# A change to a kernel

A Trainium2 kernel in raw Bass. Each change is traced through the code before it is run; then its result is given, and at the end why.

## The inputs

From the reference program:

~~~python
kernel_name = 'mk_cond_seq_d2_seqx_r8_5b48ae'
~~~

The reference program's inputs, by name, type and shape:

~~~text
x: float32 [32, 128, 128]
cond_1024: float32 [32, 128]
mask_BxSxSx11_ik0: int32 [32, 128, 128, 11]
L0_cond_W_mod: float32 [128, 768]
L0_cond_b_mod: float32 [768]
L0_cond_W_qkv: float32 [128, 3072]
L0_cond_W_out: float32 [1024, 128]
L0_cond_b_out: float32 [128]
L0_cond_W1: float32 [128, 512]
L0_cond_b1: float32 [512]
L0_cond_W2: float32 [512, 128]
L0_cond_b2: float32 [128]
L1_cond_W_self: float32 [128, 256]
L1_cond_b_self: float32 [128]
L1_cond_w_bias: float32 [11]
L1_cond_b_bias: float32 []
L1_cond_Wq: float32 [2, 128, 128]
L1_cond_bq: float32 [2, 128]
L1_cond_Wk: float32 [2, 128, 128]
L1_cond_bk: float32 [2, 128]
L1_cond_Wout: float32 [2, 16, 8, 128]
L1_cond_bout: float32 [2, 128]
~~~

## The kernel

This version passes the check below. Parts that the changes do not touch are left out, as marked.

~~~python
import numpy as np
import concourse.bass as bass
from concourse import mybir
from contextlib import ExitStack
B, T, D = 32, 128, 128
PAIRS = B // 2
HEADS, DH = 16, 64
INNER = HEADS * DH
CHUNKS = INNER // 128
MLP = 512
MCH = MLP // 128
EPS = 1e-5
QSCALE = DH ** -0.5
NG = 20
L = 11
GH, GD = 16, 8
GSCALE = float(GD) ** -0.5
NEG = -9000000000000000.0
ROWS = 3
COLS = 6
BM = 2 * NG
ROWCH = B * NG // 128
F32 = mybir.dt.float32
# ... lines 24 to 27 left out
AX = mybir.AxisListType
# ... lines 29 to 34 left out
class Step:
    def __init__(self, half, par):
        self.half, self.par, self.n = half, par, half * 2 + par
def zero_wait(eng, s, value):
    if not isinstance(value, int) or value > 0:
        eng.wait_ge(s, value)
KEPT = 12
def setup_phase(nc, g, a, ctx):
    def sb(name, shape, dt=F32):
        return ctx.enter_context(nc.sbuf_tensor(name, shape, dt))
    def sem(name):
        return ctx.enter_context(nc.semaphore(name))
    cT = sb("cT_sb", [128, B])
    sigT = sb("sigT", [128, B])
    siluT = sb("siluT", [128, B])
# ... lines 50 to 52 left out
    b_gate = sb("b_gate_rows", [B, 128])
    b_out = sb("b_out_rows", [B, 128])
    w_raw = g.early[:, 0:3 * INNER]
    w1_raw = sb("w1_raw", [128, MLP])
    rows = sb("rows_sb", [B, ROWS, 128])
    col_ps = g.bank[0][:, 0:5 * B].rearrange("p (j b) -> p j b", j=5)
    row_ps = g.bank[1][0:B, 0:256].rearrange("p (j f) -> p j f", j=2)
# ... lines 60 to 82 left out
    def sync(sp):
# ... lines 84 to 92 left out
        kept = [(g.w_out[:], a["w_out"].rearrange("(c p) f -> p c f", c=CHUNKS)),
# ... lines 94 to 100 left out
                (g.blockmask[:], a["blockmask"])]
# ... lines 102 to 104 left out
    def gpsimd(pool):
        pool.memset(g.ident[:], 0.0).then_inc(ident_steps, 1)
        pool.wait_ge(ident_steps, 1)
        pool.affine_select(out=g.ident[:], in_=g.ident[:], compare_op=ALU.not_equal, fill=1.0, base=0,
                           pattern=[[-1, 128]], channel_multiplier=1).then_inc(ident_steps, 1)
        small = [(b2T[:], a["b2T"]),
                 (b_gate[:], a["b_mod"][ROW_OF * 128:ROW_OF * 128 + 128].partition_broadcast(B)),
                 (b_out[:], a["b_out"].partition_broadcast(B))]
        for dst, src in small:
            pool.dma_start(dst, src).then_inc(small_loaded, 16)
    def store_rows(pool):
        pool.wait_ge(g.row_steps, ROWS)
        pool.dma_start(g.rows_d, rows[:]).then_inc(rows_stored, 16)
    def wait_rows(sp):
        sp.wait_ge(rows_stored, 16)
    def scalar(act):
        act.wait_ge(cond_loaded, 16)
        act.activation(sigT[:], cT[:], ACT.Exp, scale=-1.0).then_inc(sig_exp, 1)
        for n in ORDER:
            act.wait_ge(wqkv_loaded[n], 16)
            cols = slice(n * SPLIT, (n + 1) * SPLIT)
# ... lines 126 to 129 left out
    def make_silu(dve):
        dve.wait_ge(sig_exp, 1)
        dve.tensor_scalar(sigT[:], sigT[:], 1.0, None, ALU.add).then_inc(silu_steps, 1)
# ... lines 133 to 136 left out
    def save_columns(dve, part):
        dve.wait_ge(cols_ready, 1)
        dve.wait_ge(b_modT_loaded, 16)
        for n, j in list(enumerate(COL_OF))[part]:
            last = dve.tensor_scalar(g.modT[:, :, n], col_ps[:, n, :], b_modT[:, j:j + 1],
                                     float(n in (1, 3)), ALU.add, ALU.add)
# ... lines 143 to 145 left out
    def save_rows(dve):
# ... lines 147 to 150 left out
        dve.tensor_tensor(rows[:, 0, :], row_ps[:, 0, :], b_gate[:], ALU.add).then_inc(g.row_steps, 1)
        dve.tensor_copy(rows[:, 2, :], row_ps[:, 1, :]).then_inc(g.row_steps, 1)
        dve.wait_ge(g.row_steps, 2)
        dve.tensor_tensor(rows[:, 1, :], rows[:, 0, :], b_out[:], ALU.mult).then_inc(g.row_steps, 1)
    def split(dve, k):
        n = ORDER[k]
        cols = slice(n * SPLIT, (n + 1) * SPLIT)
# ... lines 158 to 162 left out
    def split_keys(pool):
        cols = slice(ORDER[1] * SPLIT, (ORDER[1] + 1) * SPLIT)
# ... lines 165 to 170 left out
    def multiply_identity(pe, count):
        for n in range(count):
            pe.matmul(g.bank[2][:, 0:128], g.ident[:], g.ident[:], start=True, stop=True)
# ... lines 174 to 195 left out
def edge_phase(nc, g, ctx):
    def sem(name):
        return ctx.enter_context(nc.semaphore(name))
    TS = T // PAIRS
# ... lines 200 to 211 left out
    MAIN = 16
    REST = NG - MAIN
    LOADS = 1 + ROWCH
    def sums_of(i, which):
        at = bass.ds(i * TS, TS) if not isinstance(i, int) else slice(i * TS, i * TS + TS)
        return g.sums[:, which].rearrange("p (j t) -> p j t", j=CELLS // TS)[:, :, at]
    def load(sp, i):
        toks = bass.ds(i * TS, TS) if not isinstance(i, int) else slice(i * TS, i * TS + TS)
        sp.dma_start(raw[:, 0:BM, :].rearrange("p r l -> p (r l)"),
                     adj_p[i][:, :, 0:NG, :].rearrange("b t m l -> t b (m l)")).then_inc(cells_loaded, 16)
        for c in range(ROWCH):
            dst = raw[:, BM + c * TS:BM + c * TS + TS, :].rearrange("p t l -> p (t l)")
            rows = g.adj[8 * c:8 * c + 8, 0:MAIN, toks, :] if c < 4 else g.adj[:, MAIN:NG, toks, :]
            sp.dma_start(dst, rows.rearrange("b m t l -> b m (t l)")).then_inc(cells_loaded, 16)
    def cast(act, i):
        act.wait_ge(cells_loaded, i * (16 * LOADS) + 16 * LOADS)
        zero_wait(act, labels_summed, i)
        act.activation(val, raw, ACT.Copy).then_inc(cells_cast, 1)
    def sum_cells(dve, i):
        dve.wait_ge(cells_cast, i + 1)
        dve.reduce_sum(sums_of(i, 0), val.rearrange("p (j k) l -> p j k l", k=TS), AX.X).then_inc(cells_summed, 1)
    def weigh(pool, i):
        pool.wait_ge(cells_summed, i + 1)
        pool.tensor_tensor(val, val, g.w_bias[:].unsqueeze(1).broadcast_to([128, CELLS, L]),
                           ALU.mult).then_inc(cells_weighted, 1)
    def sum_labels(dve, i):
        dve.wait_ge(cells_weighted, i + 1)
        dve.reduce_sum(sums_of(i, 1), val.rearrange("p (j k) l -> p j k l", k=TS), AX.X).then_inc(labels_summed, 1)
    def wait_raw_free(sp, i):
        sp.wait_ge(cells_cast, i)
    def turn_sums(pe):
        pe.wait_ge(labels_summed, PAIRS)
        for which in range(2):
            for c in range(ROWCH):
                last = pe.transpose(g.bank[which][:, c * T:c * T + T],
                                    g.sums[:, which, PAIRS * BM + c * T:PAIRS * BM + c * T + T], g.ident[:])
        last.then_inc(sums_turned, 1)
    def make_bias(dve):
        first = slice(0, PAIRS * BM)
        dve.tensor_scalar(off, g.sums[:, 0, first], 0.0, NEG, ALU.is_le, ALU.mult).then_inc(off_made, 1)
        dve.wait_ge(off_made, 1)
        dve.scalar_tensor_tensor(out=off, in0=g.sums[:, 1, first], scalar=g.b_bias[:], in1=off,
                                 op0=ALU.add, op1=ALU.add).then_inc(off_made, 1)
        dve.wait_ge(off_made, 2)
        dve.tensor_copy(g.sums[:, 0, first].rearrange("p (i j k) -> p i j k", i=PAIRS, k=TS),
                        off.rearrange("p (j i k) -> p i j k", i=PAIRS, k=TS)).then_inc(g.edges_made, 1)
    def make_turned_bias(dve):
        first = slice(0, PAIRS * BM)
        by_row = lambda t, m: t.rearrange("p (r m) -> p r m", m=m)
        from_rows = lambda bank: [(by_row(bank[:, 0:4 * T], MAIN), slice(0, MAIN)),
                                  (by_row(bank[:, 4 * T:5 * T], REST), slice(MAIN, NG))]
        dve.wait_ge(g.edges_made, 1)
        dve.wait_ge(sums_turned, 1)
        for src, at in from_rows(g.bank[0]):
            last = dve.tensor_scalar(by_row(off, NG)[:, :, at], src, 0.0, NEG, ALU.is_le, ALU.mult)
        last.then_inc(off_made, 1)
        dve.wait_ge(off_made, 3)
        for src, at in from_rows(g.bank[1]):
            last = dve.scalar_tensor_tensor(out=by_row(g.sums[:, 1, first], NG)[:, :, at], in0=src,
                                            scalar=g.b_bias[:], in1=by_row(off, NG)[:, :, at], op0=ALU.add,
                                            op1=ALU.add)
# ... lines 273 to 276 left out
def attention_phase(nc, g, ctx, setup, ffn, graph, edges):
    def sb(name, shape, dt=F32):
        return ctx.enter_context(nc.sbuf_tensor(name, shape, dt))
    def sem(name):
        return ctx.enter_context(nc.semaphore(name))
# ... lines 282 to 302 left out
    s_ps = [g.bank[n][:].rearrange("p (e j k) -> p e j k", e=2, j=4) for n in range(2)]
    t_ps = [g.bank[2][:, 512 * n:512 * n + 512] for n in range(2)]
    proj_ps = [g.bank[3][:, 512 * n:512 * n + 512] for n in range(2)]
# ... lines 306 to 323 left out
    max_ready = sem("max_ready")
# ... lines 325 to 337 left out
    def task_count(i, k):
        if not isinstance(i, int):
# ... lines 340 to 344 left out
    def wait_bank(eng, i, k):
        zero_wait(eng, proj_saved[k % 2], task_count(i, k) - 1)
    def more(i, k):
        return not isinstance(i, int) or 0 <= i + k < PAIRS
# ... lines 349 to 388 left out
    def gpsimd(pool):
        def add_bias(i):
            pool.wait_ge(residual_loaded, i * 48 + 48)
            pool.tensor_tensor(x_gb[:], x_gb[:], gate_b[:], ALU.add).then_inc(x_gb_ready, 1)
        def rstd_of(i):
            pool.wait_ge(ln_stats_made, i * 4 + 4)
            pool.tensor_tensor(rstd[:], meanvar[:, :, 1], ln_const[:, 0], ALU.add).then_inc(ln_var_eps, 1)
            pool.wait_ge(ln_var_eps, i + 1)
            pool.tensor_tensor(rstd[:], rstd[:], ln_const[:, 1], ALU.pow).then_inc(ln_rstd_made, 1)
        def normalise(i, unit):
            par = unit % 2
            pool.wait_ge(rsum_ready, i * 4 + (unit + 1))
            for grp in range(2):
                heads = slice(4 * grp, 4 * grp + 4)
                pool.tensor_tensor(p[:, par, heads, :], p[:, par, heads, :],
                                   p_rsum[:, par, heads].unsqueeze(2).broadcast_to([128, 4, T]),
                                   ALU.mult).then_inc(p_ready, 1)
        def body(i):
            normalise(i, 1)
            normalise(i, 2)
            if isinstance(i, int) and i == 0:
# ... lines 410 to 439 left out
    def tensor(pe):
# ... lines 441 to 446 left out
        def project_qk(i, k, parts=(None, None)):
            c = (QK0 + QK1).index(k)
            wait_bank(pe, i, k)
            for which in range(2):
                dst = proj_ps[k % 2][:, which * 256:which * 256 + 256]
                cols = slice(which * INNER + c * 128, which * INNER + c * 128 + 128)
# ... lines 453 to 460 left out
        def project_v(i, k, half, b):
            wait_bank(pe, i, k)
            cols = slice(2 * INNER + half * 512, 2 * INNER + half * 512 + 512)
            toks = slice(b * T, b * T + T)
# ... lines 465 to 469 left out
        def scores(i, unit, qk_body, qk_tasks):
            par, half, b = unit % 2, unit // 2 % 2, unit % 2
            for k in qk_tasks[2:]:
                wait_saved(pe, qk_body, k)
            zero_wait(pe, exp_done, i * 32 + (unit - 1) * 8)
            for j in range(4):
                for e in range(2):
                    rows = slice(64 * e, 64 * e + 64)
                    c = 4 * half + j
                    last = pe.matmul(s_ps[par][:, e, j, :], qk[rows, c, 0, b, :], qk[rows, c, 1, b, :],
# ... lines 480 to 488 left out
        def probs_v(i, unit):
            half, b = unit // 2, unit % 2
            if half:
# ... lines 492 to 496 left out
            for j in range(4):
                for e in range(2):
                    head = 8 * half + 2 * j + e
# ... lines 500 to 503 left out
        def project_out(i):
            wait_bank(pe, i, OUT)
            if isinstance(i, int) and i == 1:
                pe.wait_ge(g.kept_loaded, KEPT * 16)
                pe.wait_ge(g.w1_split, 1)
            if not (isinstance(i, int) and i == PAIRS):
                pe.wait_ge(turn_saved[0], i * 8 + 1)
            for b in range(2):
                if isinstance(i, int) and i == PAIRS:
# ... lines 513 to 572 left out
        def last_probs_v(unit):
            half, b = unit // 2, unit % 2
            if half:
# ... lines 576 to 580 left out
            for j in range(4):
                for e in range(2):
                    head = 8 * half + 2 * j + e
# ... lines 584 to 629 left out
    def scalar(act):
# ... lines 631 to 636 left out
        def save_v(i, k, half, b):
            save(i, k, v[:, b, half * 512:half * 512 + 512])
# ... lines 639 to 641 left out
        def exps(i, unit, first, count):
            par = unit % 2
            if first == 0:
                act.wait_ge(max_ready, i * 4 + (unit + 1))
# ... lines 646 to 705 left out
    def vector(dve):
# ... lines 707 to 718 left out
        def modulate(i):
            dve.tensor_copy(shsc[:], g.modT[:, bass.ds(i * 2 + 2, 2), 0:2]
                            if not isinstance(i, int) else g.modT[:, 2 * i + 2:2 * i + 4, 0:2]
# ... lines 722 to 725 left out
            for b in range(2):
                last = dve.tensor_scalar(xT[:, b * T:b * T + T], xT[:, b * T:b * T + T], shsc[:, b, 1:2],
                                         shsc[:, b, 0:1], ALU.mult, ALU.add)
# ... lines 729 to 733 left out
        def row_max(i, unit):
            par = unit % 2
            dve.wait_ge(scores_ready, i * 4 + (unit + 1))
            dve.tensor_reduce(out=neg_max[:, par, :].rearrange("p (e j) -> p e j", e=2), in_=s_ps[par],
                              op=ALU.max, axis=AX.X, negate=True).then_inc(max_ready, 1)
# ... lines 739 to 745 left out
        def save_oT(i, unit):
            half, b = unit // 2, unit % 2
            dve.wait_ge(turn_full[0], i * 8 + (2 * unit + 2))
            dve.tensor_copy(oT[:, b, 4 * half:4 * half + 4, :].rearrange("p c t -> p (c t)"),
                            t_ps[0]).then_inc(turn_saved[0], 1)
        def residual(i):
            flat = lambda t: t[:].rearrange("p b f -> p (b f)")
# ... lines 753 to 755 left out
            dve.tensor_tensor(out, out, flat(gate), ALU.mult).then_inc(gated, 1)
            dve.wait_ge(gated, i)
            dve.tensor_tensor(flat(x1), out, flat(x_gb), ALU.add).then_inc(proj_saved[1], 1)
# ... lines 759 to 797 left out
        def save_last_oT(unit):
            half, b = unit // 2, unit % 2
            dve.wait_ge(turn_full[0], LAST * 8 + WEIGHTED[unit])
            dve.tensor_copy(oT[:, b, 4 * half:4 * half + 4, :].rearrange("p c t -> p (c t)"),
# ... lines 802 to 838 left out
        part["save_columns"](dve, slice(0, 2))
# ... lines 840 to 842 left out
        part["save_columns"](dve, slice(2, 5))
# ... lines 844 to 865 left out
def step_from(s, k):
    return Step(s.half + (s.par + k) // 2, (s.par + k) % 2)
def more(s, k):
    return not isinstance(s.n, int) or 0 <= s.n + k < PAIRS
def at(s, n):
    return isinstance(s.n, int) and s.n == n
def ffn_phase(nc, g, ctx, graph, edges):
    def sb(name, shape, dt=F32):
        return ctx.enter_context(nc.sbuf_tensor(name, shape, dt))
    def sem(name):
        return ctx.enter_context(nc.semaphore(name))
# ... lines 877 to 879 left out
    x_res = sb("f_x_res", [128, 2, 2, D])
    x2 = sb("f_x2", [128, 2, 2, D])
# ... lines 882 to 895 left out
    hid_ps = [g.bank[n][:].rearrange("p (c t) -> p c t", c=MCH) for n in range(2)]
    first_turn_ps, next_turn_ps = g.bank[0][:, 0:2 * T], g.bank[2][:, 0:2 * T]
    back_ps = g.bank[2][:, 512:512 + 2 * D]
    out_ps = [g.bank[3][:, 512 * n:512 * n + 2 * T] for n in range(2)]
    x_loaded, res_loaded = sems("f_x_loaded"), sems("f_res_loaded")
# ... lines 901 to 929 left out
    def turn_ps(s):
        return first_turn_ps if at(s, 0) else next_turn_ps
    def sync(sp, store_last_x1=None, first=False):
        def load_x(s):
            sp.dma_start(x_in[:, s.par], g.x1_p[s.n]).then_inc(x_loaded[s.par], 16)
        def body(s):
            if more(s, 4):
                sp.wait_ge(xhat_ready, step_from(s, 2).n * 2 + 2)
                if at(step_from(s, 4), PAIRS - 1):
# ... lines 939 to 949 left out
    def gpsimd(pool, part=None):
        def load_res(s):
            pool.dma_start(x_res[:, s.par], g.x1_p[s.n]).then_inc(res_loaded[s.par], 16)
        def rstd_of(s):
            pool.wait_ge(meanvar_made, s.n * 2 + 2)
            pool.tensor_tensor(rstd[:], meanvar[:, :, 1], ln_const[:, 0], ALU.add).then_inc(var_eps, 1)
            pool.wait_ge(var_eps, s.n + 1)
            pool.tensor_tensor(rstd[:], rstd[:], ln_const[:, 1], ALU.pow).then_inc(rstd_made, 1)
        def store(s):
            pool.wait_ge(x2_ready, s.n + 1)
            pool.dma_start(g.x2_p[s.n], x2[:, s.par]).then_inc(x2_stored[s.par], 16)
        def body(s):
            if more(s, 2) and not at(s, -1):
                rstd_of(step_from(s, 2))
            if more(s, -2):
                store(step_from(s, -2))
                if more(s, 0):
                    if at(s, PAIRS - 1):
# ... lines 968 to 982 left out
    def tensor(pe, first=False):
        def turn(s):
            pe.wait_ge(xhat_ready, s.n * 2 + 2)
            zero_wait(pe, modulated, s.n)
# ... lines 987 to 989 left out
        def hidden(s, first):
            if first == 0:
                pe.wait_ge(xT_split, s.n * 2 + 2)
            for c in range(first, first + 2):
                dst, cols = hid_ps[s.par][:, c, :], slice(c * 128, c * 128 + 128)
# ... lines 995 to 998 left out
        def output(s):
            pe.wait_ge(gelu_done, s.n * 4 + 4)
            zero_wait(pe, gated, s.n - 1)
# ... lines 1002 to 1005 left out
        def turn_back(s):
            pe.wait_ge(gated, s.n + 1)
            zero_wait(pe, x2_ready, s.n)
# ... lines 1009 to 1011 left out
        def body(s):
# ... lines 1013 to 1018 left out
            if at(s, PAIRS):
# ... lines 1020 to 1039 left out
    def scalar(act, first=False):
# ... lines 1041 to 1045 left out
        def modulate(s):
            act.wait_ge(mod_cols_ready, s.n + 1)
            act.wait_ge(turned, s.n + 1)
            zero_wait(act, xT_split, s.n * 2)
# ... lines 1050 to 1053 left out
        def gate(s):
            act.wait_ge(gate_cols_ready, s.n + 1)
            act.wait_ge(out_full, s.n + 1)
            zero_wait(act, turned_back, s.n)
# ... lines 1058 to 1061 left out
        def body(s):
# ... lines 1063 to 1068 left out
            if at(s, PAIRS - 1):
# ... lines 1070 to 1076 left out
    def vector(dve, part=None):
        def moments(s):
            dve.wait_ge(x_loaded[s.par], s.half * 16 + 16)
# ... lines 1080 to 1090 left out
        def copy_cols(dst, s, ready):
            at = bass.ds(s.n * 2, 2) if not isinstance(s.n, int) else slice(2 * s.n, 2 * s.n + 2)
            dve.tensor_copy(dst[:, s.par], g.modT[:, at, :]).then_inc(ready, 1)
        def split(s):
            flat = xT[:].rearrange("p b t -> p (b t)")
            dve.wait_ge(modulated, s.n + 1)
            zero_wait(dve, hid_full, s.n * 2)
            dve.tensor_copy(xT_hi[:], flat).then_inc(xT_split, 1)
            dve.wait_ge(xT_split, s.n * 2 + 1)
            dve.tensor_tensor(xT_lo[:], flat, xT_hi[:].bitcast(F32), ALU.subtract).then_inc(xT_split, 1)
        def residual(s):
            flat = lambda t: t[:, s.par].rearrange("p b f -> p (b f)")
            dve.wait_ge(res_loaded[s.par], s.half * 16 + 16)
            zero_wait(dve, x2_stored[s.par], s.half * 16)
            dve.wait_ge(turned_back, s.n + 1)
            dve.tensor_tensor(flat(x2), back_ps, flat(x_res), ALU.add).then_inc(x2_ready, 1)
# ... lines 1107 to 1113 stand in the diff
            if more(s, 1) and not at(s, -1):
                copy_cols(mod_cols, step_from(s, 1), mod_cols_ready)
            if more(s, -1):
                copy_cols(gate_cols, step_from(s, -1), gate_cols_ready)
            if more(s, -2):
                residual(step_from(s, -2))
            if more(s, 1):
                split(step_from(s, 1))
            if more(s, -2):
# ... lines 1123 to 1128 stand in the diff
        if part == "normalise":
            normalise(Step(0, 0))
            copy_cols(mod_cols, Step(0, 0), mod_cols_ready)
            moments(Step(0, 1))
            return
        if part == "split":
            split(Step(0, 0))
            normalise(Step(0, 1))
            return
        run_bodies(dve, body, graph.parts["self_first"])
# ... lines 1139 to 1145 left out
def graph_phase(nc, g, ctx, edges):
    def sb(name, shape, dt=F32):
        return ctx.enter_context(nc.sbuf_tensor(name, shape, dt))
    def sem(name):
        return ctx.enter_context(nc.semaphore(name))
    def sems(name):
        return [sem(f"{name}{n}") for n in range(2)]
    HC = 128 // NG
    KC = HC * NG
    GCH = -(-GH // HC)
    HM = GH * NG
    GW = GD + 1
# ... lines 1158 to 1164 stand in the diff
    xT = sb("g_xT", [128, 2 * T])
    selfT = sb("g_selfT", [128, 2, T])
    q_bias = sb("g_q_bias", [128, 2])
# ... lines 1168 to 1174 stand in the diff
    w_max = sb("g_w_max", [128, 2, 2 * GH])
    wT = sb("g_wT", [KC, 2, GCH, T])
    r_sum = sb("g_r_sum", [128, 2, 2, GH])
# ... lines 1178 to 1185 stand in the diff
    vo_ps = g.bank[3][:, 512:1024]
    v_ps = vo_ps[0:KC, 0:2 * GH * GD].rearrange("p (d h v) -> p d h v", d=2, h=GH)
# ... lines 1188 to 1194 stand in the diff
    self_full, self_saved = sem("g_self_full"), sem("g_self_saved")
    selfT_full, selfT_saved = sem("g_selfT_full"), sem("g_selfT_saved")
    q_full, q_saved = sem("g_q_full"), sem("g_q_saved")
    k_full, k_saved = sem("g_k_full"), sem("g_k_saved")
    v_full, v_saved = sem("g_v_full"), sem("g_v_saved")
    b_gouts_added = sem("g_b_gouts_added")
    k_block_ready = sem("g_k_block_ready")
    aff_full = sem("g_aff_full")
    biased = sem("g_biased")
    max_ready = sem("g_max_ready")
    shifted = sem("g_shifted")
    exp_done = sem("g_exp_done")
    wT_full = sems("g_wT_full")
    wT_saved = sems("g_wT_saved")
    out_full = sem("g_out_full")
    r_sum_ready = sem("g_r_sum_ready")
# ... lines 1211 to 1216 stand in the diff
        for n in range(-1, 4):
            body(Step(n // 2, n % 2))
        with eng.Fori(2, PAIRS // 2 - 2) as r:
            body(Step(r, 0))
            body(Step(r, 1))
        for n in range(PAIRS - 4, PAIRS + 1):
            body(Step(n // 2, n % 2))
    def unit_count(s, b):
        return s.n * 2 + (b + 1)
    zero = Step(0, 0)
    first_step = Step(-1, 0)
    def bias_at(s, b):
        at = s.n * BM + b * NG
        return slice(at, at + NG) if isinstance(s.n, int) else bass.ds(at, NG)
    def mask_values(pool):
# ... lines 1232 to 1234 left out
        for c in range(GCH):
            heads = min(HC, GH - c * HC)
            part = v_mask[:, c * HC:c * HC + heads, :]
            for base, mult, step_h in ((0, 1, -NG), (NG - 1, -1, NG)):
                pool.affine_select(out=part, in_=part, compare_op=ALU.is_ge, fill=0.0, base=base,
                                   pattern=[[step_h, heads], [0, GD]], channel_multiplier=mult
# ... lines 1241 to 1243 left out
    def set_constants(dve):
        dve.wait_ge(g.kept_loaded, KEPT * 16)
        dve.wait_ge(mask_steps, 1 + 2 * GCH)
        for n in range(2):
            for b in range(2):
                dve.tensor_copy(v_block[:, n, b, :, :, GD],
                                v_mask[:, :, 0].unsqueeze(1).broadcast_to([KC, 2, GH]))
        dve.tensor_scalar(q_bias[:], g.gqk_b[:, 0:2], GSCALE, None, ALU.mult)
        dve.tensor_tensor(b_gsum[:], g.b_gout[:, 0:D], g.b_gout[:, D:2 * D], ALU.add).then_inc(b_gouts_added, 1)
        dve.wait_ge(b_gouts_added, 1)
        dve.tensor_tensor(b_gsum[:], b_gsum[:], g.b_self[:], ALU.add).then_inc(consts_set, 1)
    def sync(sp):
# ... lines 1256 to 1259 left out
        def load_res(s):
            sp.dma_start(x_res[:, s.par], g.x2_p[s.n]).then_inc(res_loaded[s.par], 16)
        def store(s):
            sp.wait_ge(y_ready, s.n + 1)
            sp.dma_start(g.out_p[s.n], y[:, s.par]).then_inc(y_stored[s.par], 16)
# ... lines 1265 to 1275 left out
            load(Step(0, n))
        for n in range(2):
            load_res(Step(0, n))
        for n in range(2):
            sp.wait_ge(g.x2_stored[n], PAIRS // 2 * 16)
        body(first_step)
        run_bodies(sp, body)
        for n in range(2):
            sp.wait_ge(y_stored[n], PAIRS // 2 * 16)
    def gpsimd(pool):
# ... lines 1286 to 1301 stand in the diff
            pool.tensor_tensor(self_b[:, s.par], self_nat[:, s.par],
                               b_gsum[:].unsqueeze(1).broadcast_to([128, 2, D]), ALU.add).then_inc(self_b_ready, 1)
        def body(s):
            if more(s, -1):
# ... lines 1306 to 1311 stand in the diff
        pool.wait_ge(consts_set, 1)
        body(first_step)
        run_bodies(pool, body)
    def tensor(pe, part=None):
        def turn_x(s):
            pe.wait_ge(x_loaded[s.par], s.half * 16 + 16)
            zero_wait(pe, selfT_saved, s.n)
            for b in range(2):
                last = pe.transpose(turns_ps[:, b * T:b * T + T], x_in[:, s.par, b, :], g.ident[:])
            last.then_inc(xT_full, 1)
        def self_features(s):
            pe.wait_ge(xT_saved, s.n + 1)
            zero_wait(pe, q_saved, s.n)
            for b in range(2):
                last = pe.matmul(turns_ps[:, b * D:b * D + D], xT[:, b * T:b * T + T], g.w_self[:, 0, :],
                                 start=True, stop=True)
            last.then_inc(self_full, 1)
        def turn_self(s):
            pe.wait_ge(self_saved, s.n + 1)
            for b in range(2):
                last = pe.transpose(turns_ps[:, b * T:b * T + T], self_nat[:, s.par, b, :], g.ident[:])
            last.then_inc(selfT_full, 1)
        def keys(s):
            pe.wait_ge(selfT_saved, s.n + 1)
            zero_wait(pe, wT_saved[0], unit_count(step_from(s, -2), 1))
            for d in range(2):
                last = pe.matmul(k_ps[:, d * BM:d * BM + BM], g.gqk_w[:, 2 + d, :],
                                 selfT[:, :, 0:NG], start=True, stop=True)
            last.then_inc(k_full, 1)
        def queries(s):
            if more(s, 1):
                pe.wait_ge(xT_saved, s.n + 2)
            for d in range(2):
                last = pe.matmul(turns_ps[:, d * 2 * T:d * 2 * T + 2 * T], g.gqk_w[:, d, :],
                                 selfT[:].rearrange("p b t -> p (b t)"), start=True, stop=True)
            last.then_inc(q_full, 1)
        def values(s, b):
            pe.wait_ge(kv6_ready, s.n + 1)
            zero_wait(pe, o_ready, unit_count(s, b) - 1)
            pe.matmul(v_ps.rearrange("p d h v -> p (d h v)"), kvT6[:, s.par, b].rearrange("p h m -> p (h m)"),
                      g.gout_w[:].rearrange("p d v -> p (d v)"), start=True, stop=True).then_inc(v_full, 1)
        def affinity(s, b):
            if b == 0:
                pe.wait_ge(q_saved, s.n + 1)
# ... lines 1356 to 1363 stand in the diff
            if b == 0 and more(s, 1):
                pe.wait_ge(k_saved, s.n + 2)
            for d in range(2):
                zero_wait(pe, wT_saved[d], unit_count(s, b) - 1)
                flat = w[:, b, d].rearrange("p h m -> p (h m)")
                for c in range(GCH):
                    rows = min(KC, HM - c * KC)
                    last = pe.transpose(wT_ps[d][0:rows, c * T:c * T + T], flat[:, c * KC:c * KC + rows],
                                        g.ident[:])
                last.then_inc(wT_full[d], 1)
        def weights_v(s, b):
            pe.wait_ge(v_saved, unit_count(s, b))
            for d in range(2):
                pe.wait_ge(wT_saved[d], unit_count(s, b))
                for c in range(GCH):
                    rows = min(KC, HM - c * KC)
                    heads = slice(c * HC, c * HC + rows // NG)
                    last = pe.matmul(out_ps[:, d, heads, :].rearrange("p h v -> p (h v)"),
                                     wT[0:rows, d, c, :],
                                     v_block[0:rows, s.par, b, d, heads, :].rearrange("p h v -> p (h v)"),
                                     start=True, stop=True)
            last.then_inc(out_full, 1)
        def body(s):
# ... lines 1387 to 1392 left out
            if second and not at(s, -2):
# ... lines 1394 to 1396 left out
            if second and not at(s, -2):
# ... lines 1398 to 1411 left out
        if part == "turn":
            turn_x(zero)
            return
        if part == "features":
            self_features(zero)
            return
        turn_self(zero)
# ... lines 1419 to 1422 left out
    def scalar(act, first=False):
        def save_xT(s):
            act.wait_ge(xT_full, s.n + 1)
            act.activation(xT[:], turns_ps[:, 0:2 * T], ACT.Copy).then_inc(xT_saved, 1)
        def save_selfT(s):
            act.wait_ge(selfT_full, s.n + 1)
            zero_wait(act, kv6_ready, s.n)
            act.activation(selfT[:].rearrange("p b t -> p (b t)"), turns_ps[:, 0:2 * T], ACT.Identity,
                           bias=g.b_selfT[:]).then_inc(selfT_saved, 1)
        def copy_keys(s):
            act.wait_ge(selfT_saved, s.n + 1)
            zero_wait(act, v_full, unit_count(step_from(s, -2), 1))
            act.activation(kvT6[:, s.par], selfT[:, :, 0:NG].unsqueeze(2).broadcast_to([128, 2, HC, NG]),
                           ACT.Copy).then_inc(kv6_ready, 1)
        def save_q(s):
            act.wait_ge(q_full, s.n + 1)
            for d in range(2):
                last = act.activation(qT[:, d].rearrange("p b t -> p (b t)"), turns_ps[:, d * 2 * T:d * 2 * T + 2 * T],
                                      ACT.Identity, bias=q_bias[:, d:d + 1], scale=GSCALE)
            last.then_inc(q_saved, 1)
        def save_k(s):
            zero_wait(act, k_block_ready, s.n * 2)
            act.wait_ge(k_full, s.n + 1)
            for d in range(2):
# ... lines 1447 to 1452 stand in the diff
            act.activation(flat, flat, ACT.Exp).then_inc(exp_done, 1)
        def save_wT(s, b):
            for d in range(2):
                act.wait_ge(wT_full[d], unit_count(s, b))
                full_rows = HM // KC
                act.activation(wT[:, d, 0:full_rows, :].rearrange("p c t -> p (c t)"),
                               wT_ps[d][0:KC, 0:full_rows * T], ACT.Copy)
                rest = HM - full_rows * KC
                act.activation(wT[0:rest, d, full_rows, :], wT_ps[d][0:rest, full_rows * T:GCH * T],
                               ACT.Copy).then_inc(wT_saved[d], 1)
        def body(s):
            here, nxt, second = more(s, 0), more(s, 1), more(s, 2)
# ... lines 1465 to 1470 stand in the diff
                save_wT(s, 1)
            if more(s, 3):
                save_xT(step_from(s, 3))
            if nxt:
                weights(step_from(s, 1), 0)
            if second:
                save_k(step_from(s, 2))
                save_q(step_from(s, 2))
                copy_keys(step_from(s, 2))
        if first:
            save_xT(zero)
            return
        save_selfT(zero)
        act.wait_ge(consts_set, 1)
# ... lines 1485 to 1502 stand in the diff
            dve.wait_ge(v_full, unit_count(s, b))
            dve.tensor_tensor(v_block[:, s.par, b, :, :, 0:GD], v_ps,
# ... lines 1505 to 1521 stand in the diff
            dve.reciprocal(r_sum[:, b], out_ps[:, :, :, GD]).then_inc(r_sum_ready, 1)
        def save_out(s, b):
            dve.wait_ge(r_sum_ready, unit_count(s, b))
# ... lines 1525 to 1537 stand in the diff
                add_bias(s, 1)
            if more(s, -1):
                invert_sums(step_from(s, -1), 1)
                save_out(step_from(s, -1), 1)
            if here:
                row_max(s, 1)
                save_v(s, 0)
                shift_scores(s, 1)
            if second and not at(s, -2):
                save_self(step_from(s, 2))
            if nxt:
                add_bias(step_from(s, 1), 0)
            if here:
                invert_sums(s, 0)
                save_out(s, 0)
            if nxt:
                row_max(step_from(s, 1), 0)
            if here:
# ... lines 1556 to 1567 stand in the diff
            return
        dve.wait_ge(g.edges_made, 2)
        body(first_step)
        run_bodies(dve, body)
    return Programs(sync=sync, gpsimd=gpsimd, tensor=tensor, scalar=scalar, vector=vector, mask_values=mask_values,
                    set_constants=set_constants,
                    turn_first=lambda pe: tensor(pe, "turn"), features_first=lambda pe: tensor(pe, "features"),
                    save_first=lambda act: scalar(act, True), self_first=lambda dve: vector(dve, True))
def build(nc, a):
    with ExitStack() as ctx:
        def sb(name, shape, dt=F32):
            return ctx.enter_context(nc.sbuf_tensor(name, shape, dt))
        g = Kept()
        g.rows_d = nc.dram_tensor("rows_scratch", (B, ROWS, D), F32, kind="Internal").ap()
        x1_d = nc.dram_tensor("x1_scratch", (B, T, D), F32, kind="Internal").ap()
        x2_d = nc.dram_tensor("x2_scratch", (B, T, D), F32, kind="Internal").ap()
# ... lines 1584 to 1586 left out
        g.rows_p = g.rows_d.rearrange("(i b) r f -> i b r f", b=2)
        g.adj = a["mask"]
        g.ident = sb("ident", [128, 128])
        g.modT = sb("modT", [128, B, COLS])
        g.wq_hi = sb("w_qkv_hi", [128, 3 * INNER], F32R)
        g.wq_lo = sb("w_qkv_lo", [128, 3 * INNER], F32R)
        g.w_out = sb("w_out_sb", [128, CHUNKS, D])
        g.w1_hi = sb("w1_hi", [128, MLP], F32R)
        g.w1_lo = sb("w1_lo", [128, MLP], F32R)
        g.b1T = sb("b1T_sb", [128, MCH])
# ... lines 1597 to 1604 stand in the diff
        g.gout_w = sb("gout_w", [128, 2, GH * GD])
# ... lines 1606 to 1612 stand in the diff
        g.w1_split = ctx.enter_context(nc.semaphore("w1_split"))
        g.x1_stored = ctx.enter_context(nc.semaphore("x1_stored"))
        g.x2_stored = [ctx.enter_context(nc.semaphore(f"x2_stored{n}")) for n in range(2)]
        g.early = sb("early", [128, 3 * INNER])
        g.sums = sb("edge_sums", [128, 2, PAIRS * BM + ROWCH * T])
        g.edges_made = ctx.enter_context(nc.semaphore("edges_made"))
        g.wide = sb("wide", [128, CHUNKS * 2 * 2 * T])
        g.bank = [ctx.enter_context(nc.psum_tensor(f"banks{n}", [128, 1024], F32)) for n in range(4)]
        setup = setup_phase(nc, g, a, ctx)
        edges = edge_phase(nc, g, ctx)
        graph = graph_phase(nc, g, ctx, edges)
        ffn = ffn_phase(nc, g, ctx, graph, edges)
        attention = attention_phase(nc, g, ctx, setup, ffn, graph, edges)
# ... lines 1626 to 1651 left out
def kernel(**inputs):
    import numpy as _np
# ... lines 1654 to 1657 left out
    t = {k: _np.asarray(v) for k, v in inputs.items()}
    gqk = _np.stack([t["L1_cond_Wq"][0], t["L1_cond_Wq"][1], t["L1_cond_Wk"][0], t["L1_cond_Wk"][1]])
    gb = _np.stack([t["L1_cond_bq"][0], t["L1_cond_bq"][1], t["L1_cond_bk"][0], t["L1_cond_bk"][1]])
    laid = {
        "x": t["x"], "cT": t["cond_1024"].T, "mask": t["mask_BxSxSx11_ik0"],
        "w_mod": t["L0_cond_W_mod"], "b_mod": t["L0_cond_b_mod"],
        "b_modT": t["L0_cond_b_mod"].reshape(6, D).T,
        "w_qkv": t["L0_cond_W_qkv"], "w_out": t["L0_cond_W_out"], "b_out": t["L0_cond_b_out"],
        "w1": t["L0_cond_W1"], "b1T": t["L0_cond_b1"].reshape(MCH, 128).T,
        "w2": t["L0_cond_W2"], "b2T": t["L0_cond_b2"].reshape(D, 1),
        "w_selfT": t["L1_cond_W_self"].T, "b_self": t["L1_cond_b_self"],
        "w_bias": t["L1_cond_w_bias"], "b_bias": t["L1_cond_b_bias"].reshape(1),
# ... lines 1670 to 1676 stand in the diff
        value = _np.ascontiguousarray(value)
        arrays[f"in_{name}"] = value
        ap = nc.dram_tensor(f"in_{name}", value.shape, _mybir.dt.from_np(value.dtype), kind="ExternalInput").ap()
        a[name] = ap
    a["out"] = nc.dram_tensor("out_0", (B, T, D), F32, kind="ExternalOutput").ap()
    build(nc, a)
    r = _run(nc, [arrays], core_ids=[0])
    return r.results[0]["out_0"]
~~~

## The check

Each version is built for the chip and then run in the instruction-level simulator with its race detector on. The run must end, and the outputs must be finite and agree with the reference within bounds. A version can fail by a data race, a semaphore race, a deadlock, NaN or inf, wrong values, a read of memory that it has not written, or a refusal by the build. The simulator fills memory that was never written with NaN and refuses most reads of bytes that still belong to an earlier tile. The race detector takes semaphore waits and drains, with what follows from them, as order. Queue order serves between TensorE's matmuls and transposes, except in the row-tile case below; on another engine it does not order a compute instruction's write after an earlier compute instruction's read, whatever the distance. It also counts as data races, when nothing orders them, two engines on one PSUM bank and 32-partition quadrant, reads included; two matmuls from different row tiles of one tiling mode into one bank and quadrant; and two Pool instructions in which different Q7 cores both read or both write the same 16 partitions, the cores being counted from each operand's start partition. A wait on an engine's compute instruction covers its earlier compute instructions. Most reads of SBUF or PSUM bytes last written under another tensor's name are refused, padding included.

## Change 1, to the kernel above

~~~diff
--- before.py
+++ after.py
@@ -1107,7 +1107,11 @@
         def sum_rows(s):
             at = bass.ds(s.n * 2, 2) if not isinstance(s.n, int) else slice(2 * s.n, 2 * s.n + 2)
             dve.wait_ge(x2_ready, s.n + 1)
-            dve.reduce_sum(g.row_sums[:, at], x2[:, s.par], AX.X).then_inc(g.rows_summed, 1)
+            dve.reduce_sum(g.nonzero[:, at], x2[:, s.par], AX.X).then_inc(g.rows_summed, 1)
+        def test_rows(s):
+            at = bass.ds(s.n * 2, 2) if not isinstance(s.n, int) else slice(2 * s.n, 2 * s.n + 2)
+            dve.wait_ge(g.rows_summed, s.n + 1)
+            dve.tensor_scalar(g.nonzero[:, at], g.nonzero[:, at], 0.0, None, ALU.not_equal).then_inc(g.rows_tested, 1)
         def body(s):
             if more(s, 2) and not at(s, -1):
                 moments(step_from(s, 2))
@@ -1123,6 +1127,8 @@
                 sum_rows(step_from(s, -2))
             if more(s, 2):
                 normalise(step_from(s, 2))
+            if more(s, -2):
+                test_rows(step_from(s, -2))
         if part == "moments":
             moments(Step(0, 0))
             return
@@ -1158,7 +1164,6 @@
     x_in = sb("g_x_in", [128, 2, 2, D])
     x_res = sb("g_x_res", [128, 2, 2, D])
     q_row = sb("g_q_row", [128, 2, 2, D])
-    nonzero = sb("g_nonzero", [128, 2])
     self_nat = sb("g_self", [128, 2, 2, D])
     self_b = sb("g_self_b", [128, 2, 2, D])
     b_gsum = sb("g_b_sum", [128, D])
@@ -1168,7 +1173,8 @@
     qT = sb("g_qT", [128, 2, 2, T])
     kT = sb("g_kT", [128, 2, 2, NG])
     kvT6 = sb("g_kvT6", [128, 2, 2, HC, NG])
-    k_block = sb("g_k_block", [128, 2, 2, 2, GH, NG])
+    HALF = GH // 2
+    k_block = sb("g_k_block", [128, 2, 2, 2, HALF, NG])
     v_mask = sb("g_v_mask", [KC, GH, GD])
     v_block = sb("g_v_block", [KC, 2, 2, 2, GH, GW])
     w = sb("g_w", [128, 2, 2, GH, NG])
@@ -1178,8 +1184,8 @@
     o = sb("g_o", [128, 2, 2, 2, GH * GD])
     o_sum = sb("g_o_sum", [128, 2, D])
     y = sb("g_y", [128, 2, 2, D])
-    aff_ps = [g.bank[n][:].rearrange("p (d c) -> p d c", d=2)[:, :, 0:HM]
-              .rearrange("p d (h m) -> p d h m", h=GH) for n in range(2)]
+    aff_ps = [g.bank[n][:].rearrange("p (s c) -> p s c", s=2)[:, :, 0:HM]
+              .rearrange("p s (d h m) -> p s d h m", d=2, h=GH // 2) for n in range(2)]
     wT_ps = [g.bank[2][:, 512 * n:512 * n + GCH * T] for n in range(2)]
     k_ps = g.bank[2][:, GCH * T:GCH * T + 2 * BM]
     turns_ps = g.bank[3][:, 0:512]
@@ -1188,7 +1194,6 @@
     out_ps = vo_ps[:, 0:2 * GH * GW].rearrange("p (d h v) -> p d h v", d=2, h=GH)
     x_loaded, res_loaded, q_row_loaded = sems("g_x_loaded"), sems("g_res_loaded"), sems("g_q_row_loaded")
     y_stored = sems("g_y_stored")
-    nonzero_ready = sem("g_nonzero_ready")
     self_b_ready = sem("g_self_b_ready")
     kv6_ready = sem("g_kv6_ready")
     xT_full, xT_saved = sem("g_xT_full"), sem("g_xT_saved")
@@ -1211,6 +1216,7 @@
     o_ready = sem("g_o_ready")
     o_added = sem("g_o_added")
     y_ready = sem("g_y_ready")
+    rectified = sem("g_rectified")
     consts_set = sem("g_consts_set")
     mask_steps = sem("g_mask_steps")
     def run_bodies(eng, body):
@@ -1286,16 +1292,22 @@
         def block_keys(s, b):
             if b == 0:
                 pool.wait_ge(k_saved, s.n + 1)
-            pool.tensor_tensor(k_block[:, s.par, b], g.blockmask[:].rearrange("p (h m) -> p h m", h=GH).unsqueeze(1)
-                               .broadcast_to([128, 2, GH, NG]),
-                               kT[:, :, b, :].unsqueeze(2).broadcast_to([128, 2, GH, NG]),
+            pool.tensor_tensor(k_block[:, s.par, b], g.blockmask[:].rearrange("p (h m) -> p h m", h=HALF).unsqueeze(1)
+                               .broadcast_to([128, 2, HALF, NG]),
+                               kT[:, :, b, :].unsqueeze(2).broadcast_to([128, 2, HALF, NG]),
                                ALU.mult).then_inc(k_block_ready, 1)
         def sum_outputs(s):
             pool.wait_ge(o_ready, unit_count(s, 1))
+            zero_wait(pool, y_ready, s.n)
             pool.tensor_tensor(o_sum[:], o[:, s.par, :, 0, :], o[:, s.par, :, 1, :],
                                ALU.add).then_inc(o_added, 1)
             pool.wait_ge(o_added, s.n * 2 + 1)
             pool.tensor_tensor(o_sum[:], o_sum[:], self_b[:, s.par], ALU.add).then_inc(o_added, 1)
+        def finish(s):
+            pool.wait_ge(rectified, s.n + 1)
+            pool.wait_ge(res_loaded[s.par], s.half * 16 + 16)
+            zero_wait(pool, y_stored[s.par], s.half * 16)
+            pool.tensor_tensor(y[:, s.par], o_sum[:], x_res[:, s.par], ALU.add).then_inc(y_ready, 1)
         def add_output_bias(s):
             zero_wait(pool, o_added, s.n * 2 - 2)
             pool.wait_ge(self_saved, s.n + 1)
@@ -1306,6 +1318,8 @@
                 sum_outputs(step_from(s, -1))
             if more(s, 1):
                 add_output_bias(step_from(s, 1))
+            if more(s, -1):
+                finish(step_from(s, -1))
             if more(s, 2):
                 block_keys(step_from(s, 2), 0)
                 block_keys(step_from(s, 2), 1)
@@ -1356,8 +1370,10 @@
             pe.wait_ge(k_block_ready, unit_count(s, b))
             zero_wait(pe, shifted, unit_count(s, b) - 2)
             for d in range(2):
-                last = pe.matmul(aff_ps[b][:, d].rearrange("p h m -> p (h m)"), qT[:, d, b, :],
-                                 k_block[:, s.par, b, d].rearrange("p h m -> p (h m)"), start=True, stop=True)
+                for half in range(2):
+                    rows = slice(64 * half, 64 * half + 64)
+                    last = pe.matmul(aff_ps[b][:, half, d].rearrange("p h m -> p (h m)"), qT[rows, d, b, :],
+                                     k_block[rows, s.par, b, d].rearrange("p h m -> p (h m)"), start=True, stop=True)
             last.then_inc(aff_full, 1)
         def turn_w(s, b):
             pe.wait_ge(exp_done, unit_count(s, b))
@@ -1447,6 +1463,9 @@
                 last = act.activation(kT[:, d].rearrange("p b m -> p (b m)"), k_ps[:, d * BM:d * BM + BM],
                                       ACT.Identity, bias=g.gqk_b[:, 2 + d:3 + d])
             last.then_inc(k_saved, 1)
+        def rectify(s):
+            act.wait_ge(o_added, s.n * 2 + 2)
+            act.activation(o_sum[:], o_sum[:], ACT.Relu).then_inc(rectified, 1)
         def weights(s, b):
             act.wait_ge(shifted, unit_count(s, b))
             flat = w[:, b].rearrange("p d h m -> p (d h m)")
@@ -1465,6 +1484,8 @@
             if here:
                 save_wT(s, 0)
                 weights(s, 1)
+            if more(s, -1):
+                rectify(step_from(s, -1))
             if second and not at(s, -2):
                 save_selfT(step_from(s, 2))
             if here:
@@ -1485,18 +1506,17 @@
         body(first_step)
         run_bodies(act, body)
     def vector(dve, first=False):
-        def find_nonzero(s):
-            at = bass.ds(s.n * 2, 2) if not isinstance(s.n, int) else slice(2 * s.n, 2 * s.n + 2)
-            dve.wait_ge(g.rows_summed, s.n + 1)
-            dve.tensor_scalar(nonzero[:], g.row_sums[:, at], 0.0, None, ALU.not_equal).then_inc(nonzero_ready, 1)
+        def nonzero_row(s, b):
+            at = s.n * 2 + b
+            return g.nonzero[:, at:at + 1] if isinstance(at, int) else g.nonzero[:, bass.ds(at, 1)]
         def save_self(s):
-            dve.wait_ge(nonzero_ready, s.n + 1)
+            dve.wait_ge(g.rows_tested, s.n + 1)
             dve.wait_ge(q_row_loaded[s.par], s.half * 16 + 16)
             zero_wait(dve, self_b_ready, s.n - 1)
             dve.wait_ge(self_full, s.n + 1)
             for b in range(2):
                 last = dve.scalar_tensor_tensor(out=self_nat[:, s.par, b, :], in0=q_row[:, s.par, b, :],
-                                                scalar=nonzero[:, b:b + 1], in1=turns_ps[:, b * D:b * D + D],
+                                                scalar=nonzero_row(s, b), in1=turns_ps[:, b * D:b * D + D],
                                                 op0=ALU.mult, op1=ALU.add)
             last.then_inc(self_saved, 1)
         def save_v(s, b):
@@ -1505,17 +1525,21 @@
                               v_mask[:].unsqueeze(1).broadcast_to([KC, 2, GH, GD]), ALU.mult).then_inc(v_saved, 1)
         def add_bias(s, b):
             dve.wait_ge(aff_full, unit_count(s, b))
-            dve.tensor_tensor(aff_ps[b], aff_ps[b],
-                              g.sums[:, :, bias_at(s, b)].unsqueeze(2)
-                              .broadcast_to([128, 2, GH, NG]),
-                              ALU.add).then_inc(biased, 1)
-        by_head = lambda t: t.rearrange("p (d h) -> p d h", d=2)
+            for half in range(2):
+                last = dve.tensor_tensor(aff_ps[b][:, half], aff_ps[b][:, half],
+                                         g.sums[:, :, bias_at(s, b)].unsqueeze(2)
+                                         .broadcast_to([128, 2, HALF, NG]), ALU.add)
+            last.then_inc(biased, 1)
+        by_head = lambda t: t.rearrange("p (s h) -> p s h", s=2)
+        by_half = lambda t: t.rearrange("p s d h m -> p s (d h) m")
         def row_max(s, b):
             dve.wait_ge(biased, unit_count(s, b))
-            dve.reduce_max(by_head(w_max[:, b]), aff_ps[b], AX.X).then_inc(max_ready, 1)
+            dve.reduce_max(by_head(w_max[:, b]), by_half(aff_ps[b]), AX.X).then_inc(max_ready, 1)
         def shift_scores(s, b):
             dve.wait_ge(max_ready, unit_count(s, b))
-            dve.tensor_tensor(w[:, b], aff_ps[b], by_head(w_max[:, b]).unsqueeze(3).broadcast_to([128, 2, GH, NG]),
+            dve.tensor_tensor(w[:, b].rearrange("p d (s h) m -> p s d (h m)", s=2),
+                              aff_ps[b].rearrange("p s d h m -> p s d (h m)"),
+                              w_max[:, b].unsqueeze(2).broadcast_to([128, 2 * GH, NG]),
                               ALU.subtract).then_inc(shifted, 1)
         def invert_sums(s, b):
             dve.wait_ge(out_full, unit_count(s, b))
@@ -1525,13 +1549,6 @@
             dve.tensor_tensor(o[:, s.par, b].rearrange("p d (h v) -> p d h v", h=GH), out_ps[:, :, :, 0:GD],
                               r_sum[:, b].unsqueeze(3).broadcast_to([128, 2, GH, GD]),
                               ALU.mult).then_inc(o_ready, 1)
-        def finish(s):
-            dve.wait_ge(o_added, s.n * 2 + 2)
-            dve.wait_ge(res_loaded[s.par], s.half * 16 + 16)
-            zero_wait(dve, y_stored[s.par], s.half * 16)
-            flat = lambda t: t.rearrange("p b f -> p (b f)")
-            dve.scalar_tensor_tensor(out=flat(y[:, s.par]), in0=flat(o_sum[:]), scalar=0.0,
-                                     in1=flat(x_res[:, s.par]), op0=ALU.max, op1=ALU.add).then_inc(y_ready, 1)
         def body(s):
             here, nxt, second = more(s, 0), more(s, 1), more(s, 2)
             if here:
@@ -1556,12 +1573,7 @@
                 save_v(s, 1)
             if nxt:
                 shift_scores(step_from(s, 1), 0)
-            if more(s, -1):
-                finish(step_from(s, -1))
-            if more(s, 3):
-                find_nonzero(step_from(s, 3))
         if first:
-            find_nonzero(zero)
             edges.parts["make_bias"](dve)
             save_self(zero)
             edges.parts["make_turned_bias"](dve)
@@ -1597,8 +1609,9 @@
         g.w2 = sb("w2_sb", [128, MCH, D])
         g.w_self = sb("w_self_sb", [128, 2, D])
         g.b_selfT = sb("b_selfT_sb", [128, 1])
-        g.row_sums = sb("row_sums", [128, B])
+        g.nonzero = sb("nonzero_rows", [128, B])
         g.rows_summed = ctx.enter_context(nc.semaphore("rows_summed"))
+        g.rows_tested = ctx.enter_context(nc.semaphore("rows_tested"))
         g.b_self = sb("b_self_sb", [128, D])
         g.gqk_w = sb("gqk_w", [128, 4, D])
         g.gqk_b = sb("gqk_b", [128, 4])
@@ -1606,7 +1619,7 @@
         g.b_gout = sb("b_gout_sb", [128, 2 * D])
         g.w_bias = sb("w_bias_sb", [128, L])
         g.b_bias = sb("b_bias_sb", [128, 1])
-        g.blockmask = sb("blockmask", [128, GH * NG])
+        g.blockmask = sb("blockmask", [128, GH // 2 * NG])
         g.kept_loaded = ctx.enter_context(nc.semaphore("kept_loaded"))
         g.row_steps = ctx.enter_context(nc.semaphore("row_steps"))
         g.part_split = [ctx.enter_context(nc.semaphore(f"part_split{k}")) for k in range(3 * INNER // 512)]
@@ -1670,7 +1683,7 @@
         "gqkT": gqk.transpose(2, 0, 1), "gbT": gb.T,
         "w_goutT": t["L1_cond_Wout"].transpose(3, 0, 1, 2).reshape(D, 2, GH * GD),
         "b_gout": t["L1_cond_bout"].reshape(2 * D),
-        "blockmask": _np.kron(_np.eye(GH), _np.ones((GD, NG))).astype(_np.float32),
+        "blockmask": _np.kron(_np.tile(_np.eye(GH // 2), (2, 1)), _np.ones((GD, NG))).astype(_np.float32),
     }
     arrays, a = {}, {}
     for name, value in laid.items():
~~~

### Trace

1. Hunks in order.
- ffn `sum_rows` now writes `g.nonzero[:, at]`. New `test_rows` tests it in place and increments `g.rows_tested`; it is called at the end of the ffn vector body.
- graph `nonzero` tile and `nonzero_ready` are dropped.
- `k_block` becomes [128,2,2,2,8,20], with `HALF`=8.
- `aff_ps` becomes [128, s=2, d=2, 8, 20] over `g.bank[0..1]`.
- `rectified` is a new semaphore.
- Pool: `block_keys` is reshaped, `sum_outputs` waits on `y_ready`, and `finish` arrives from Vector.
- PE: `affinity` issues four matmuls of 64 rows.
- ACT: `rectify` does Relu on `o_sum` in place.
- Vector: `nonzero_row` is a pointer scalar; `add_bias` is split in two; `row_max` and `shift_scores` get new views; `finish` and `find_nonzero` go.
- build: `g.nonzero` [128,32], `rows_tested`, `blockmask` [128,160], and its host value.

2. Row flags. `sum_rows(s)` writes columns 2n and 2n+1 and increments `rows_summed`; `test_rows(s)` waits `rows_summed` >= n+1 on the same engine. Both run under `more(s, -2)`: step 2 handles n=0, a loop step handles its own register n, and step 17 would handle 15. `save_self(s)` waits `g.rows_tested` >= n+1. For `save_self(zero)` that is 1, reached in the same body where `rows_summed` reached 1, so the removed `find_nonzero(zero)` asked for no earlier body. The bytes are written under the name `nonzero_rows` before each read. No later write hits a tested column.

3. The pointer scalar. In the loop, `save_self(step_from(s, 2))` gives `g.nonzero[:, bass.ds(at, 1)]`, a [128,1] fp32 operand at a register-held offset. Is that legal? Other places copy moving columns into a fixed tile first: `modulate` copies `g.modT` into `shsc`, and `copy_cols` does the same. That is a hint of a limit, but not a line that states one. The Trainium skill's SBUF page allows that a start address may be held in a register, without excluding scalars. Dtype is fp32 and 4-byte steps keep alignment. The value is right: at = 2n+b selects the row of batch b. This remains an open risk of refusal, not a shown fault.

4. PSUM layout. `g.bank[n]` is 1024 fp32, which is two banks of 512. With `(s c)`, s=2, half 0 is the first bank, columns 0 to 319, and half 1 the second. The row tiles 0 and 64 therefore write different banks. Do two row tiles meet in one bank? In `affinity`, d=0 and d=1 of half 0 share bank s=0 but have the same row tile. So no. Each matmul has start=True over its own 160 columns; clearing bits leaves the data of the other d, as the skill's PSUM page states, and nothing accumulates.

5. Mathematics of the split. Rows 0 to 63 are heads 0 to 7 with 8 features each. `kron(tile(eye(8),(2,1)), ones((8,20)))` is 128x160, so row 64+8h+v has ones in block h, meaning head 8+h. `k_block` [128,2,8,20] is mask times `kT` per d. The 64-row product for half gives heads 8*half+h, as `aff_ps[b][:, half, d]` expects. Both operands start at partition 64 for half 1, so the row tile agrees. K=64, output 128x160 is within a bank.

6. `add_bias`: out and in0 are [128,2,8,20] in PSUM; `g.sums` gives [128,2,20] broadcast over 8. One PSUM tensor input, legal. The increment stands on the last of the two, and a wait on it covers the first. `aff_full` stands on the last of four matmuls, which complete in program order.

7. `row_max`: d stride 160 equals 8*20, so `(d h)` merges; input [128,2,16,20], output [128,2,16], index s*16+d*8+h. `shift_scores`: out is `w` viewed with s stride 160, d stride 320, run 160; in0 is [128,2,2,160]; in1 is `w_max` as [128,32,20]. Do the differing shapes pair correctly? Flat order on all three is s, d, h, m, and 640 elements each, so the streams pair right; each pattern has at most three free dims. Whether the builder demands equal shapes is not shown by the printed lines. Head order in `w` is again d, 8s+h, so `weights` and `turn_w` are unaffected.

8. `o_sum` chain. `sum_outputs(n)` waits `y_ready` >= n, thus `finish(n-1)` has read `o_sum`. It makes `o_added` 2n+1, then 2n+2. `rectify(n)` waits 2n+2; `finish(n)` waits `rectified` n+1. For n=0: 1, 2, rectified 1, y_ready 1. For n=15: 31, 32, 16, 16. Relu then add equals the old max then add. Each operand is SBUF, and Pool's partitions match per core. `y` waits `y_stored`, and `x_res` waits `res_loaded`.

9. Removed Vector wait. Old `finish` made Vector wait on `o_added`, which ordered `save_out(n)` after the Pool read of the same `o` slot in `sum_outputs(n-2)`. What orders it now? `save_out` itself has only `r_sum_ready`. Follow `out_full`: `weights_v(n,0)` waits `wT_saved`, from `save_wT(n,0)` in ACT body n. ACT body n-1 contained `rectify(n-2)`, which waited `o_added` 2(n-2)+2. So Pool's read precedes that ACT instruction and, through PE, `invert_sums(n,0)`. For n=15: `rectify(13)` waits 28 in body 14, before `save_wT(15,0)`. The order closes, the last steps included, and b=1 comes later still.

10. Deadlock. Pool body n: `sum_outputs(n-1)` needs `o_ready` from Vector `save_out(n-1,1)`, early in Vector body n, before `shift_scores(n,1)`. `add_output_bias(n+1)` needs `save_self(n+1)` from Vector body n-1. `finish(n-1)` needs `rectify(n-1)`, after `weights(n,1)` in ACT body n, which needs `shifted` from Vector body n. That needs `aff_full(n,1)`, whose `k_block` came in Pool body n-2. No edge returns to Pool's later `block_keys(n+2)`. That waits `save_k(n+2)` at the end of ACT body n, and its next users are in later bodies. No cycle. At step 16 `rectify(15)` and `finish(15)` both run.

11. The `body` that calls `load_res` is in hidden lines; `y_ready` still follows the read of `x_res`, now on Pool, so `store`'s wait on it, if ahead of that call, would hold as before. Space shrinks on balance.

12. Weighing: no race, wrong value or cycle was found. The riskiest new accesses are the reuse of `o` without Vector's `o_added` wait, closed by `act.wait_ge(o_added, s.n * 2 + 2)` ahead of `save_wT`, and the two operand forms of steps 3 and 7, where a build refusal is possible but not shown. The forecast is a pass, with refusal the main alternative.

Verdict before the run: it passes the check (chance of passing: 64 in 100).

### Result

The version passed the check. It also gave the right result on a Trainium2 chip.

## Why change 1 passed

A near version failed with a data race:

~~~text
PsumBankConflict: PSUM bank conflict (core 0): PE WRITE(banks0) and the earlier PE WRITE(banks0) both use PSUM bank 0, partitions 0-31, and nothing orders them: the earlier instruction is PE instruction #3150 and engine PE is only synchronized with PE instructions through #3149. PSUM collision: two Tensor Engine matmuls from different row tiles (stationary operands at SBUF partitions 0 and 64, tiling mode 64x128) write the same PSUM bank quadrant (partitions 0-127 and 0-127) without ordering. The PE array runs different row tiles of one tiling mode concurrently; on trn2 this is NRT error 1004 (PSUM_COLLISION) at 4 or more fp32 columns per matmul and silently wrong sums at 1-2 columns.
[cut]
~~~

From that version to this one (the hunks that bear on the fault; one other is left out):

~~~diff
--- before.py
+++ after.py
@@ -1185,6 +1185,6 @@
     o_sum = sb("g_o_sum", [128, 2, D])
     y = sb("g_y", [128, 2, 2, D])
-    aff_ps = [g.bank[n][:].rearrange("p (d c) -> p d c", d=2)[:, :, 0:HM]
-              .rearrange("p d (h m) -> p d h m", h=GH) for n in range(2)]
+    aff_ps = [g.bank[n][:].rearrange("p (s c) -> p s c", s=2)[:, :, 0:HM]
+              .rearrange("p s (d h m) -> p s d h m", d=2, h=GH // 2) for n in range(2)]
     wT_ps = [g.bank[2][:, 512 * n:512 * n + GCH * T] for n in range(2)]
     k_ps = g.bank[2][:, GCH * T:GCH * T + 2 * BM]
@@ -1370,8 +1370,9 @@
             pe.wait_ge(k_block_ready, unit_count(s, b))
             zero_wait(pe, shifted, unit_count(s, b) - 2)
-            for d, half in ((0, 0), (1, 1), (0, 1), (1, 0)):
-                rows, heads = slice(64 * half, 64 * half + 64), slice(HALF * half, HALF * half + HALF)
-                last = pe.matmul(aff_ps[b][:, d, heads, :].rearrange("p h m -> p (h m)"), qT[rows, d, b, :],
-                                 k_block[rows, s.par, b, d].rearrange("p h m -> p (h m)"), start=True, stop=True)
+            for d in range(2):
+                for half in range(2):
+                    rows = slice(64 * half, 64 * half + 64)
+                    last = pe.matmul(aff_ps[b][:, half, d].rearrange("p h m -> p (h m)"), qT[rows, d, b, :],
+                                     k_block[rows, s.par, b, d].rearrange("p h m -> p (h m)"), start=True, stop=True)
             last.then_inc(aff_full, 1)
         def turn_w(s, b):
~~~

The place most easily broken is `affinity`, where one 128-row matmul per `d` became two of 64 rows. Operands starting at partitions 0 and 64 are different row tiles, which the PE array may run at once.

The rule comes from the PSUM skill page and is repeated by the message: two row tiles of one tiling mode may not write one bank and quadrant unordered. TensorE queue order does not serve there.

In this version `.rearrange("p (s c) -> p s c", s=2)` cuts each 1024-column tensor into two banks of 512 columns, and the output `aff_ps[b][:, half, d]` picks the bank by `half`. Each bank thus receives one row tile only; its two `d` outputs take columns 0 to 159 and 160 to 319.

The near version picked the bank by `d`, in the order `((0, 0), (1, 1), (0, 1), (1, 0))`. Bank 0 of `banks0` then took `half` 0 and, two matmuls later, `half` 1. That pair fits the message, which names partitions 0 and 64, mode 64x128 and bank 0 of `banks0`, though not the source lines. Alternating the banks gave no order.

Before the change, each bank took a single 128-row matmul, so no second row tile existed. The later hunks make `add_bias`, `row_max` and `shift_scores` follow the new layout.

The trace in hindsight. The forecast was right. Step 4 decided it: bank by `half`, one row tile in each.

Step 2 is false at "a loop step handles its own register n": `test_rows(step_from(s, -2))` handles the pair two steps back. Its conclusion stands.

The counts of step 8 (31, 32, 16, 16), the chain of step 9 (wait of 28 in body 14) and the 640 elements of step 7 recount correctly.

The result settles two doubts: the register-held pointer scalar of step 3, and the differently shaped operands of step 7, are accepted by the build and gave right values on the chip. Step 11 rested on the left-out `body` that calls `load_res`.

To carry over. When a matmul is split along its contraction rows into row tiles of one tiling mode, check that outputs of different row tiles go to different PSUM banks or quadrants, or that a wait or an explicit drain orders them; disjoint columns or alternating issue order within a shared bank and quadrant do not order them.
